# Start-up of the mix phase: placement of the raw time-mix weights, and the order of the first weight split, first transposes and bias products on the tensor and vector engines

A Trainium2 kernel in raw Bass, reviewed for correctness before it was run.

## The reference

~~~python
import numpy as np
import jax
import jax.numpy as jnp
def _softmax(x, axis=-1):
    return jax.nn.softmax(x, axis=axis)
def _gelu(x):
    return jax.nn.gelu(x, approximate=True)
def _silu(x):
    return jax.nn.silu(x)
def _sigmoid(x):
    return jax.nn.sigmoid(x)
def _layernorm(x, axis=-1, eps=1e-05):
    m = jnp.mean(x, axis=axis, keepdims=True)
    v = jnp.var(x, axis=axis, keepdims=True)
    return (x - m) / jnp.sqrt(v + eps)
def _scatter_add(tgt, idx, src, axis=0):
    return tgt.at[idx].add(src)
def _segment_sum(src, seg, n):
    return jax.ops.segment_sum(src, seg, n)
kernel_name = 'mk_seq_preln_d1_jaxref_r4_e4cb5b'
def setup_inputs(seed: int=0):
    np.random.seed(seed)
    _w = jnp.asarray
    def _L0_attn_setup():
        import jax, jax.numpy as jnp
        import numpy as np
        LN_EPS = 1e-05
        WKV_EPS = 1e-08
        def _layernorm(x, g, b):
            mu = jnp.mean(x, axis=-1, keepdims=True)
            var = jnp.mean((x - mu) ** 2, axis=-1, keepdims=True)
            return (x - mu) * jax.lax.rsqrt(var + LN_EPS) * g + b
        def _time_mix(xn, Wr, Ww, Wk, Wv, Wo, time_decay):
            r = jax.nn.sigmoid(jnp.einsum('bsd,ed->bse', xn, Wr))
            w = -jnp.exp(jnp.einsum('bsd,ed->bse', xn, Ww))
            k = jnp.einsum('bsd,ed->bse', xn, Wk)
            v = jnp.einsum('bsd,ed->bse', xn, Wv)
            ewk = jnp.exp(w + k)
            decay = jnp.exp(time_decay)
            def step(carry, inp):
                num, den = carry
                e, vt = inp
                num = decay * num + e * vt
                den = decay * den + e
                wkv = num / (den + WKV_EPS)
                return ((num, den), wkv)
            B, S, D = xn.shape
            init = (jnp.zeros((B, D), xn.dtype), jnp.zeros((B, D), xn.dtype))
            (num_f, den_f), wkv = jax.lax.scan(step, init, (jnp.swapaxes(ewk, 0, 1), jnp.swapaxes(v, 0, 1)))
            wkv = jnp.swapaxes(wkv, 0, 1)
            out = jnp.einsum('bsd,ed->bse', r * wkv, Wo)
            final_state = jnp.stack([num_f, den_f], axis=1)
            return (out, final_state)
        def _channel_mix(xn, Wkey, Wval, Wrec):
            k = jnp.einsum('bsd,fd->bsf', xn, Wkey)
            k = jnp.square(jax.nn.relu(k))
            v = jnp.einsum('bsf,df->bsd', k, Wval)
            r = jax.nn.sigmoid(jnp.einsum('bsd,ed->bse', xn, Wrec))
            return r * v
        def _reference_tuple_inner(x, ln1_g, ln1_b, ln2_g, ln2_b, Wr, Ww, Wk, Wv, Wo, time_decay, time_first, Wkey, Wval, Wrec):
            tm, new_state = _time_mix(_layernorm(x, ln1_g, ln1_b), Wr, Ww, Wk, Wv, Wo, time_decay)
            x = x + tm
            x = x + _channel_mix(_layernorm(x, ln2_g, ln2_b), Wkey, Wval, Wrec)
            return (x, new_state)
        key = jax.random.key(seed)
        ks = jax.random.split(key, 16)
        B, S, D, F = (4, 512, 256, 1024)
        xavier_d = float(np.sqrt(6.0 / (D + D)))
        xavier_df = float(np.sqrt(6.0 / (D + F)))
        u = lambda k, sh, s: jax.random.uniform(k, sh, jnp.float32, -s, s)
        return {'x': jax.random.normal(ks[0], (B, S, D), jnp.float32), 'ln1_g': jnp.ones((D,), jnp.float32), 'ln1_b': jnp.zeros((D,), jnp.float32), 'ln2_g': jnp.ones((D,), jnp.float32), 'ln2_b': jnp.zeros((D,), jnp.float32), 'Wr': u(ks[1], (D, D), xavier_d), 'Ww': u(ks[2], (D, D), xavier_d), 'Wk': u(ks[3], (D, D), xavier_d), 'Wv': u(ks[4], (D, D), xavier_d), 'Wo': u(ks[5], (D, D), xavier_d), 'time_decay': jax.random.uniform(ks[6], (D,), jnp.float32, -1.0, 0.0), 'time_first': jax.random.uniform(ks[7], (D,), jnp.float32, -1.0, 1.0), 'Wkey': u(ks[8], (F, D), xavier_df), 'Wval': u(ks[9], (D, F), xavier_df), 'Wrec': u(ks[10], (D, D), xavier_d)}
    _L0_attn_in = _L0_attn_setup()
    def _L0_ffn_setup():
        import jax, jax.numpy as jnp
        import numpy as np
        DMODEL = 256
        N_EXPERTS = 32
        EXPERT_SIZE = 128
        N_HEADS = 4
        WEIGHT_SCALE = 1.0
        key = jax.random.key(seed)
        k0, k1, k2, k3 = jax.random.split(key, 4)
        x = jax.random.normal(k0, (2, 512, DMODEL), dtype=jnp.float32)
        expert_sel = jax.random.normal(k1, (N_EXPERTS, DMODEL), dtype=jnp.float32) * DMODEL ** (-0.5)
        keys = jax.random.normal(k2, (N_EXPERTS, DMODEL, EXPERT_SIZE), dtype=jnp.float32) * DMODEL ** (-0.5)
        values = jax.random.normal(k3, (N_EXPERTS, EXPERT_SIZE, DMODEL), dtype=jnp.float32) * (N_EXPERTS * EXPERT_SIZE) ** (-0.5)
        return {'x': x, 'expert_sel': expert_sel, 'keys': keys, 'values': values}
    _L0_ffn_in = _L0_ffn_setup()
    _d = {'L0_attn_x': _L0_attn_in['x'], 'L0_attn_ln1_g': _L0_attn_in['ln1_g'], 'L0_attn_ln1_b': _L0_attn_in['ln1_b'], 'L0_attn_ln2_g': _L0_attn_in['ln2_g'], 'L0_attn_ln2_b': _L0_attn_in['ln2_b'], 'L0_attn_Wr': _L0_attn_in['Wr'], 'L0_attn_Ww': _L0_attn_in['Ww'], 'L0_attn_Wk': _L0_attn_in['Wk'], 'L0_attn_Wv': _L0_attn_in['Wv'], 'L0_attn_Wo': _L0_attn_in['Wo'], 'L0_attn_time_decay': _L0_attn_in['time_decay'], 'L0_attn_time_first': _L0_attn_in['time_first'], 'L0_attn_Wkey': _L0_attn_in['Wkey'], 'L0_attn_Wval': _L0_attn_in['Wval'], 'L0_attn_Wrec': _L0_attn_in['Wrec'], 'L0_ffn_expert_sel': _L0_ffn_in['expert_sel'], 'L0_ffn_keys': _L0_ffn_in['keys'], 'L0_ffn_values': _L0_ffn_in['values']}
    _x0 = _d['L0_attn_x']
    _d['L0_attn_x'] = jax.random.normal(jax.random.fold_in(jax.random.key(seed), 1), (8, 1024, 256), dtype=_x0.dtype)
    del _x0
    return _d
def reference(L0_attn_x, L0_attn_ln1_g, L0_attn_ln1_b, L0_attn_ln2_g, L0_attn_ln2_b, L0_attn_Wr, L0_attn_Ww, L0_attn_Wk, L0_attn_Wv, L0_attn_Wo, L0_attn_time_decay, L0_attn_time_first, L0_attn_Wkey, L0_attn_Wval, L0_attn_Wrec, L0_ffn_expert_sel, L0_ffn_keys, L0_ffn_values):
    def _L0_attn_ref(x, ln1_g, ln1_b, ln2_g, ln2_b, Wr, Ww, Wk, Wv, Wo, time_decay, time_first, Wkey, Wval, Wrec):
        import jax, jax.numpy as jnp
        import numpy as np
        LN_EPS = 1e-05
        WKV_EPS = 1e-08
        def _layernorm(x, g, b):
            mu = jnp.mean(x, axis=-1, keepdims=True)
            var = jnp.mean((x - mu) ** 2, axis=-1, keepdims=True)
            return (x - mu) * jax.lax.rsqrt(var + LN_EPS) * g + b
        def _time_mix(xn, Wr, Ww, Wk, Wv, Wo, time_decay):
            r = jax.nn.sigmoid(jnp.einsum('bsd,ed->bse', xn, Wr))
            w = -jnp.exp(jnp.einsum('bsd,ed->bse', xn, Ww))
            k = jnp.einsum('bsd,ed->bse', xn, Wk)
            v = jnp.einsum('bsd,ed->bse', xn, Wv)
            ewk = jnp.exp(w + k)
            decay = jnp.exp(time_decay)
            def step(carry, inp):
                num, den = carry
                e, vt = inp
                num = decay * num + e * vt
                den = decay * den + e
                wkv = num / (den + WKV_EPS)
                return ((num, den), wkv)
            B, S, D = xn.shape
            init = (jnp.zeros((B, D), xn.dtype), jnp.zeros((B, D), xn.dtype))
            (num_f, den_f), wkv = jax.lax.scan(step, init, (jnp.swapaxes(ewk, 0, 1), jnp.swapaxes(v, 0, 1)))
            wkv = jnp.swapaxes(wkv, 0, 1)
            out = jnp.einsum('bsd,ed->bse', r * wkv, Wo)
            final_state = jnp.stack([num_f, den_f], axis=1)
            return (out, final_state)
        def _channel_mix(xn, Wkey, Wval, Wrec):
            k = jnp.einsum('bsd,fd->bsf', xn, Wkey)
            k = jnp.square(jax.nn.relu(k))
            v = jnp.einsum('bsf,df->bsd', k, Wval)
            r = jax.nn.sigmoid(jnp.einsum('bsd,ed->bse', xn, Wrec))
            return r * v
        def _reference_tuple_inner(x, ln1_g, ln1_b, ln2_g, ln2_b, Wr, Ww, Wk, Wv, Wo, time_decay, time_first, Wkey, Wval, Wrec):
            tm, new_state = _time_mix(_layernorm(x, ln1_g, ln1_b), Wr, Ww, Wk, Wv, Wo, time_decay)
            x = x + tm
            x = x + _channel_mix(_layernorm(x, ln2_g, ln2_b), Wkey, Wval, Wrec)
            return (x, new_state)
        return _reference_tuple_inner(x, ln1_g, ln1_b, ln2_g, ln2_b, Wr, Ww, Wk, Wv, Wo, time_decay, time_first, Wkey, Wval, Wrec)[0]
    def _L0_ffn_ref(x, expert_sel, keys, values):
        import jax, jax.numpy as jnp
        import numpy as np
        DMODEL = 256
        N_EXPERTS = 32
        EXPERT_SIZE = 128
        N_HEADS = 4
        WEIGHT_SCALE = 1.0
        B, S, D = x.shape
        xt = x.reshape(-1, D)
        N = xt.shape[0]
        sel_logits = jnp.einsum('nd,ed->ne', xt, expert_sel)
        gates = jax.nn.sigmoid(sel_logits)
        sel_val, sel_idx = jax.lax.top_k(gates, N_HEADS)
        gate_full = jnp.zeros_like(gates).at[jnp.arange(N)[:, None], sel_idx].set(sel_val)
        scores = jax.nn.relu(jnp.einsum('nd,edf->nef', xt, keys))
        scores = scores * gate_full[:, :, None]
        out = jnp.einsum('nef,efv->nv', scores, values)
        return out.reshape(B, S, -1)
    x = L0_attn_x
    x = x + _L0_attn_ref(_layernorm(x, axis=-1), L0_attn_ln1_g, L0_attn_ln1_b, L0_attn_ln2_g, L0_attn_ln2_b, L0_attn_Wr, L0_attn_Ww, L0_attn_Wk, L0_attn_Wv, L0_attn_Wo, L0_attn_time_decay, L0_attn_time_first, L0_attn_Wkey, L0_attn_Wval, L0_attn_Wrec)
    x = x + _L0_ffn_ref(_layernorm(x, axis=-1), L0_ffn_expert_sel, L0_ffn_keys, L0_ffn_values)
    return x
_drawn_inputs = setup_inputs
def setup_inputs(seed=0):
    import zlib
    import numpy as np
    out = dict(_drawn_inputs(seed))
    spreads = {'L0_attn_ln1_g': (1.0, 0.2),
     'L0_attn_ln1_b': (0.0, 0.1),
     'L0_attn_ln2_g': (1.0, 0.2),
     'L0_attn_ln2_b': (0.0, 0.288)}
    factors = {}
    for name, (base, spread) in spreads.items():
        noise = np.random.default_rng([zlib.crc32(name.encode()), seed]).standard_normal(out[name].shape)
        drawn = base * np.exp(spread * noise) if base else spread * noise
        out[name] = jnp.asarray(drawn.astype(out[name].dtype))
    for name, factor in factors.items():
        out[name] = (out[name] * factor).astype(out[name].dtype)
    return out
~~~

## The kernel before

This version passed the check below.

Parts that the change does not touch are left out, as marked.

~~~python
from contextlib import ExitStack
import numpy as np
import concourse.bass as bass
from concourse import mybir
F32 = mybir.dt.float32
F32R = mybir.dt.float32r
BF16 = mybir.dt.bfloat16
U32 = mybir.dt.uint32
I32 = mybir.dt.int32
ALU = mybir.AluOpType
ACT = mybir.ActivationFunctionType
AX_X = mybir.AxisListType.X
P = 128
LN_EPS = 1e-5
WKV_EPS = 1e-8
B, S, D, F = 8, 1024, 256, 1024
E, DE, TOPK = 32, 128, 4
N = B * S
TILE = 512
NT = N // TILE
J = TILE // P
KD = D // P
KF = F // P
assert S == 2 * TILE and D == 256
ROW = D + TOPK
BLOCK = 256
SUB = BLOCK // P
MAIN = N - TILE
LIST = MAIN + BLOCK
OVERFLOW = E * LIST
EMPTY = OVERFLOW + TOPK * TILE
LIST_ROWS = EMPTY + BLOCK
assert (TOPK + 1) * (MAIN + 1) > N * TOPK
RING = 8
UNIT = P
UNITS = -(-((N * TOPK - E) // UNIT + E) // (SUB * RING)) * SUB * RING
NSTEPS = UNITS // SUB
NBLOCKS = UNITS
OUT_ROWS = N * TOPK
W = KD * DE + D
LOADS = 8
ROUND_FIRST, SPLIT_FIRST = 3, 4
FILLS = 4
RESID_PIECES = 4
RESID_PIECE = N // P // RESID_PIECES
PART = E // LOADS
SPACED = 2 * OUT_ROWS
C_IDENT, C_TRI, C_EXPERT, C_LIST, C_OUTROW, C_BLOCK = 0, 128, 256, 288, 320, 336
C_END = C_BLOCK + UNITS
# ... lines 50 to 53 left out
def program(nc, x, w_time, w_out, w_rec, w_key, w_val, ln_params, decay_in, sel_in, expert_in,
            consts_in, out, lists, expert_rows, residual):
    with ExitStack() as whole:
        def sem(name):
            return whole.enter_context(nc.semaphore(name))
        def keep(name, shape, dt=F32):
            return whole.enter_context(nc.sbuf_tensor(name, shape, dt))
        consts = keep("consts", [P, C_END])
        gates = keep("gates", [P, N // P, TOPK])
        list_end = keep("list_end", [P, E])
# ... lines 64 to 67 left out
        tri_bf = keep("tri_bf", [P, P], BF16)
        ident = consts[:, C_IDENT:C_IDENT + P]
        HALF = E * W * 4
        arena_at = -(-nc.sbuf_base // 32) * 32
        keep("arena", [P, 2, E * W])
        assert nc.sbuf_base == arena_at + 2 * HALF
        experts_w = nc.alloc_sbuf_tensor_at("experts_w", [P, 2, E, W], F32R, offset=arena_at)
        experts_raw = nc.alloc_sbuf_tensor_at("experts_raw", [P, E, W], F32, offset=arena_at + HALF)
        plan_expert = keep("plan_expert", [P, UNITS], I32)
        plan_row = keep("plan_row", [P, UNITS], I32)
        plan_mark = keep("plan_mark", [P, UNITS])
        fill_row = keep("fill_row", [P, E], I32)
        plan_ready = sem("plan_ready")
        with ExitStack() as mix:
            mix_phase(nc, mix, sem, locals())
        resid = nc.alloc_sbuf_tensor_at("resid", [P, N // P, D], F32, offset=arena_at)
        assert N // P * D * 4 <= HALF
        resid_loaded = [sem(f"resid_loaded_{h}") for h in ("first", "rest")]
        with ExitStack() as experts:
            expert_phase(nc, experts, sem, locals())
        with ExitStack() as combine:
            combine_phase(nc, combine, sem, locals())
def mix_phase(nc, mix, sem, g):
    x, out = g["x"], g["out"]
    consts, gates, list_end, zeros = g["consts"], g["gates"], g["list_end"], g["zeros"]
    count, full = g["count"], g["full"]
    ones_bf, tri_bf, ident = g["ones_bf"], g["tri_bf"], g["ident"]
    residual, lists = g["residual"], g["lists"]
    experts_w, experts_raw, plan_ready = g["experts_w"], g["experts_raw"], g["plan_ready"]
    plan_expert, plan_row, plan_mark, fill_row = (g[n] for n in ("plan_expert", "plan_row", "plan_mark",
                                                                 "fill_row"))
    def sb(name, shape, dt=F32):
        return mix.enter_context(nc.sbuf_tensor(name, shape, dt))
    taken = [0, 0]
    def shared(half, name, shape, dt=F32R):
        start = taken[half]
        taken[half] += int(np.prod(shape)) * 4
        assert taken[half] <= g["HALF"]
        return nc.alloc_sbuf_tensor_at(name, [P] + shape, dt, offset=g["arena_at"] + half * g["HALF"] + start)
    def parts(half, name, shape):
        hi = shared(half, f"{name}_hi", shape)
        start = taken[half]
        lo = shared(half, f"{name}_lo", shape)
        raw = nc.alloc_sbuf_tensor_at(f"{name}_raw", [P] + shape, F32,
                                      offset=g["arena_at"] + half * g["HALF"] + start)
        return hi, lo, raw
    LO_ROW, BIAS_ROWS = 32, P
    wt_hi, wt_lo, raw_t = parts(1, "wt", [4, KD, D])
    wo_hi, wo_lo, raw_o = parts(1, "wo", [KD, D])
    wk_hi, wk_lo, raw_k = parts(0, "wk", [KD, F])
    wv_hi, wv_lo, raw_v = parts(0, "wv", [KF, D])
    wr_hi, wr_lo = (sb(f"wr_{h}", [P, KD, D], F32R) for h in ("hi", "lo"))
    raw_r = nc.alloc_sbuf_tensor_at("wr_raw", [P, KD, D], F32, offset=g["arena_at"] + g["HALF"] - KD * D * 4)
    rec_bias = sb("rec_bias", [BIAS_ROWS, D], F32R)
    ones_rows = sb("ones_rows", [BIAS_ROWS, P], F32R)
    sel = sb("sel", [P, KD, E])
    decay = sb("decay", [P, KD])
    bias_t = sb("bias_t", [P, 8])
    bias_k = sb("bias_k", [P, KF])
    minus_half = sb("minus_half", [P, J])
    two_eps = sb("two_eps", [P, 1])
    rec_bias_raw = sb("rec_bias_raw", [BIAS_ROWS, D])
    bias_columns = sb("bias_columns", [P, KD, BIAS_ROWS])
    ones_f = sb("ones_f", [P, P])
    ln = sb("ln", [P, 4, KD])
    loaded = {n: sem(f"loaded_{n}") for n in "consts t k v o r ln decay sel".split()}
    bias_done = sem("bias_done")
    folded = sem("folded")
    split_hi = sem("split_hi")
    split_lo = sem("split_lo")
    split_rest = sem("split_rest")
    setup_v = sem("setup_v")
    KRING = 4
    x_sb = sb("x_sb", [P, 2, J, D])
    xn1 = shared(1, "xn1", [2, J, D], F32)
    ratio = sb("ratio", [P, 2, J])
    xn1t_hi, xn1t_lo = (shared(1, f"xn1t_{h}", [KD, TILE]) for h in ("hi", "lo"))
    th_r = shared(1, "th_r", [KD, TILE], F32)
    u = shared(1, "u", [KD, TILE], F32)
    den = shared(1, "den", [KD, TILE], F32)
    num = shared(1, "num", [KD, TILE], F32)
    carry = sb("carry", [P, 2, KD])
    y_hi, y_lo = (shared(1, f"y_{h}", [KD, TILE]) for h in ("hi", "lo"))
    xp = sb("xp", [P, 2, J, D])
    xn2 = shared(1, "xn2", [J, D], F32)
    xn2t_hi, xn2t_lo = (sb(f"xn2t_{h}", [P, KD, TILE], F32R) for h in ("hi", "lo"))
    kr = sb("kr", [P, KRING, TILE])
    ksq = sb("ksq", [P, KRING, TILE])
    k_hi, k_lo = (shared(0, f"k_{h}", [KF, TILE]) for h in ("hi", "lo"))
    th_c = sb("th_c", [P, J, D])
    rows = sb("rows", [P, 2, J, ROW])
# ... lines 159 to 191 left out
    ps = mix.enter_context(nc.psum_tensor("ps", [P, 8, 512], F32))
    TR, PR, VAL, MISC = 0, 2, 4, 6
    PLAN = PR
# ... lines 195 to 233 left out
    STEPS = NT + 3
    OUTPUTS_AT, RANKS_AT, ROUTE_AT = 4, 2, 5
# ... lines 236 to 257 left out
    with nc.Block() as block:
        @block.sync
        def _(sp):
            sp.dma_start(x_sb[:, 0], x[0:TILE, :].rearrange("(j p) d -> p j d", p=P)).then_inc(x_loaded[0], 16)
            for name, to, source in (("decay", decay[:], "decay_in"), ("ln", ln[:], "ln_params"),
                                     ("t", raw_t[:], "w_time"), ("consts", consts[:], "consts_in"),
                                     ("o", raw_o[:], "w_out"), ("k", raw_k[:], "w_key"),
                                     ("r", raw_r[:], "w_rec"), ("v", raw_v[:], "w_val"),
                                     ("sel", sel[:], "sel_in")):
                sp.dma_start(to, g[source]).then_inc(loaded[name], 16)
            sp.wait_ge(setup_v, 1)
            for row in range(OVERFLOW, LIST_ROWS, UNIT):
# ... lines 270 to 288 left out
            fill(sp, 0, E // 2)
            for stored in x1_stored:
                sp.wait_ge(stored, 16 * NT // 2)
        @block.tensor
        def _(pe):
            def transposes(dst, src, k, ready):
                for j in range(J):
                    mm = pe.transpose(ps[:, dst + k, j * P:(j + 1) * P], src[:, j, k * P:(k + 1) * P], ident)
                mm.then_inc(ready, 1)
            def passes(bank, w_parts, x_parts, n_k, ready):
                (w_hi, w_lo), (x_hi, x_lo) = w_parts, x_parts
                last = 3 * n_k - 1
                n = 0
                for k in range(n_k):
                    for w, m in ((w_hi, x_hi), (w_hi, x_lo), (w_lo, x_hi)):
                        mm = pe.matmul(bank, w(k), m(k), start=n == 0, stop=n == last)
                        n += 1
                mm.then_inc(ready, 1)
            def t1(tile, q):
                after(pe, xn1_ready, tile + 1)
                after(pe, xn2t_ready, 2 * tile - 2)
                after(pe, rank_used, tile - 3)
                after(pe, eg_exp, tile - 2)
                for k in range(KD):
                    transposes(TR, xn1[:, q], k, t1_ready)
            def step(t, p, pair):
                has_t, has_u, has_v, has_next, _ = stages(t)
                U, V = t - 1, t - 2
                opening, closing = (isinstance(t, int) and t == n for n in (NT - 1, NT))
                def second_transposes():
                    if has_u:
                        after(pe, xn2_ready, U + 1)
                        after(pe, rank_used, V)
                        for k in range(KD):
                            transposes(TR, xn2, k, t2_ready)
                if isinstance(t, int) and t == 0:
                    pe.wait_ge(loaded["ln"], 16)
                    pe.wait_ge(loaded["t"], 16)
                    for m in range(8):
                        for k in range(KD):
                            mm = pe.matmul(ps[:, MISC, m:m + 1], raw_t[:, m // 2, k, (m % 2) * P:(m % 2 + 1) * P],
                                           ln[:, 1, k:k + 1], start=k == 0, stop=k == KD - 1)
                    mm.then_inc(bias_done, 1)
                    pe.wait_ge(loaded["consts"], 16)
                    t1(t, 0)
                    pe.wait_ge(split_lo, 1)
                if has_t:
                    for m in range(8):
                        if m == 0:
                            after(pe, xn1t_ready, 2 * t + 2)
                            after(pe, kr_ready, KF * (t - 1) - 1)
                        elif m == 1:
                            after(pe, kr_ready, KF * (t - 1))
                        elif m in (2, 3):
                            pe.wait_ge(u_ready, 2 * t + m - 1)
                        elif m in (4, 5):
                            pe.wait_ge(thr_ready, 2 * t + m - 3)
                        elif m == 6:
                            second_transposes()
                            after(pe, cm_ready, t - 1)
                        c = slice((m % 2) * P, (m % 2 + 1) * P)
                        passes(ps[:, (PR if m < 6 else VAL) + m % 2, :],
                               (lambda k: wt_hi[:, m // 2, k, c], lambda k: wt_lo[:, m // 2, k, c]),
                               (lambda k: xn1t_hi[:, k, :], lambda k: xn1t_lo[:, k, :]), KD, proj_ready)
                elif has_u:
                    second_transposes()
                if isinstance(t, int) and t == 0:
                    pe.wait_ge(loaded["k"], 16)
                    for m in range(KF):
                        for k in range(KD):
                            pe.matmul(ps[:, MISC + 1, D + m:D + m + 1], raw_k[:, k, m * P:(m + 1) * P],
                                      ln[:, 3, k:k + 1], start=k == 0, stop=k == KD - 1)
                    pe.wait_ge(loaded["r"], 16)
                    for k in range(KD):
                        mm = pe.matmul(ps[0:BIAS_ROWS, MISC + 1, 0:D], bias_columns[:, k, :], raw_r[:, k, :],
                                       start=k == 0, stop=k == KD - 1)
                    mm.then_inc(bias_done, 1)
                def key(m):
                    if m == 0:
                        if isinstance(t, int) and U == 0:
                            pe.wait_ge(split_rest, 1)
                        pe.wait_ge(xn2t_ready, 2 * U + 2)
                    if m < 2:
                        if has_t:
# ... lines 373 to 394 left out
                if has_v:
# ... lines 396 to 398 left out
                    elif isinstance(t, int) and V == 0:
                        pe.wait_ge(loaded["sel"], 16)
                    for j in range(J):
                        for k in range(KD):
# ... lines 403 to 424 left out
                if has_next:
                    t1(t + 1, 1 - p)
                def ranks():
                    pe.wait_ge(mask_ready, V + 1)
# ... lines 429 to 442 left out
                def outputs():
                    if isinstance(t, int) and t == 0:
                        pe.wait_ge(split_lo, 2)
                    pe.wait_ge(y_ready, 2 * t + 2)
                    if has_u:
# ... lines 448 to 490 left out
        def _(act):
# ... lines 492 to 495 left out
            def ln_apply(n, dst, src, tile, ready):
                act.wait_ge(rs_ready[n], tile + 1)
                for j in range(J):
                    ins = act.activation(dst[:, j, 0:D], src[:, j, :], ACT.Identity, scale=rs[:, n, j:j + 1],
                                         bias=shift_n[:, n, j:j + 1])
                ins.then_inc(ready, 1)
            def step(t, p, pair):
                has_t, has_u, has_v, has_next, _ = stages(t)
                U, V = t - 1, t - 2
                last = isinstance(t, int) and V == NT - 1
                if isinstance(t, int) and t == 0:
                    act.wait_ge(loaded["decay"], 16)
                    act.activation(decay[:], decay[:], ACT.Exp)
                    act.wait_ge(loaded["ln"], 16)
                    act.wait_ge(loaded["t"], 16)
                    for k in range(KD):
                        ins = act.activation(wt_hi[:, :, k, :], raw_t[:, :, k, :], ACT.Identity,
                                             scale=ln[:, 0, k:k + 1])
                    ins.then_inc(split_hi, 1)
                    act.wait_ge(x_loaded[0], 16)
                    ln_apply(0, xn1[:, 0], x_sb[:, 0], t, xn1_ready)
                    hi1(t)
                    act.wait_ge(loaded["o"], 16)
                    act.activation(wo_hi[:], raw_o[:], ACT.Copy).then_inc(split_hi, 1)
                    act.wait_ge(setup_v, 4)
                if has_t:
# ... lines 522 to 593 left out
                if has_u:
# ... lines 595 to 597 left out
                    for h in range(2):
                        ins = act.activation(th_c[:, 2 * h:2 * h + 2, :],
                                             ps[:, MISC + h, :].rearrange("p (j d) -> p j d", j=2),
                                             ACT.Tanh, scale=0.5)
                    ins.then_inc(thc_ready, 1)
                if has_next:
                    hi1(t + 1)
# ... lines 605 to 617 left out
                if isinstance(t, int) and t == 0:
                    for n, (hi, raw) in enumerate(((wk_hi, raw_k), (wr_hi, raw_r), (wv_hi, raw_v))):
                        act.wait_ge(folded, n + 1)
                        act.activation(hi[:], raw[:], ACT.Copy).then_inc(split_hi, 1)
                if last:
                    round_experts(SPLIT_FIRST, LOADS)
# ... lines 624 to 632 left out
        def _(dve):
            def settled(s, n):
                settled_on(dve, s, n)
            def ln_stats(n, src, tile):
                after(dve, rs_ready[n], tile)
                for j in range(J):
                    ins = dve.bn_stats(stats[:, n, j, :], src[:, j, :])
                ins.then_inc(stats_ready[n], 1)
            def ln_aggr(n, tile):
                settled(stats_ready[n], tile + 1)
                for j in range(J):
                    ins = dve.bn_aggr(mv[:, n, j, :], stats[:, n, j, :])
                ins.then_inc(mv_ready[n], 1)
            def lo1(tile):
                for k in range(KD):
                    dve.wait_ge(hi1_ready, 2 * tile + k + 1)
                    dve.tensor_tensor(xn1t_lo[:, k, :], ps[:, TR + k, :], xn1t_hi[:, k, :].bitcast(F32),
                                      ALU.subtract).then_inc(xn1t_ready, 1)
            def split(hi, lo, raw, n):
                dve.wait_ge(split_hi, n + 1)
                dve.tensor_tensor(lo[:], raw[:], hi[:].bitcast(F32),
                                  ALU.subtract).then_inc(split_lo, 1)
            def split_experts(first, end):
                for n in range(first, end):
                    dve.wait_ge(experts_rounded, n + 1)
                    dve.tensor_tensor(experts_w[:, 1, part(n), :], experts_raw[:, part(n), :],
                                      experts_w[:, 0, part(n), :].bitcast(F32),
                                      ALU.subtract).then_inc(experts_split, 1)
            def first_norm_stats(tile, q):
                ln_stats(0, x_sb[:, q], tile)
                ln_aggr(0, tile)
            def step(t, p, pair):
                has_t, has_u, has_v, has_next, _ = stages(t)
                U, V = t - 1, t - 2
                opening, closing = (isinstance(t, int) and t == n for n in (NT - 1, NT))
                if isinstance(t, int) and t == 0:
                    dve.memset(minus_half[:], -0.5)
                    dve.memset(two_eps[:], 2.0 * WKV_EPS)
                    dve.memset(ones_f[:], 1.0)
                    dve.memset(zeros[:], 0.0).then_inc(setup_v, 1)
                    dve.wait_ge(x_loaded[0], 16)
                    first_norm_stats(t, 0)
                    dve.wait_ge(setup_v, 1)
                    dve.tensor_copy(ones_bf[:], ones_f[:])
                    dve.tensor_copy(ones_rows[:], ones_f[0:BIAS_ROWS, :])
                    dve.tensor_copy(bias_columns[:], zeros[:, 0:KD * BIAS_ROWS].rearrange("p (k h) -> p k h", k=KD)
                                    ).then_inc(setup_v, 1)
                    dve.wait_ge(bias_done, 1)
                    dve.wait_ge(loaded["ln"], 16)
                    dve.tensor_copy(bias_t[:], ps[:, MISC, 0:8]).then_inc(setup_v, 1)
                    dve.wait_ge(setup_v, 2)
                    for row in (0, LO_ROW):
                        dve.tensor_copy(bias_columns[:, :, row], ln[:, 3, :])
                    dve.wait_ge(setup_v, 3)
                    dve.tensor_scalar(bias_t[:, 2:4], bias_t[:, 2:4], 0.5, None, ALU.mult).then_inc(setup_v, 1)
                    dve.wait_ge(loaded["consts"], 16)
                    dve.tensor_copy(tri_bf[:], consts[:, C_TRI:C_TRI + P])
                    dve.tensor_copy(list_end[:], consts[:, C_LIST:C_LIST + E])
                    dve.tensor_copy(out_row[:], consts[:, C_OUTROW:C_OUTROW + J * TOPK]
                                    .rearrange("p (j k) -> p j k", j=J))
                    dve.wait_ge(split_hi, 1)
                    for k in range(KD):
                        ins = dve.scalar_tensor_tensor(wt_lo[:, :, k, :], raw_t[:, :, k, :], ln[:, 0, k:k + 1],
                                                       wt_hi[:, :, k, :].bitcast(F32), ALU.mult, ALU.subtract)
                    ins.then_inc(split_lo, 1)
                    lo1(t)
                    split(wo_hi, wo_lo, raw_o, 1)
                if has_u:
                    dve.wait_ge(o_ready, U + 1)
                    landed(dve, x1_stored, p, pair, 3)
                    after(dve, x3_ready, U - 1)
                    for j in range(J):
                        ins = dve.scalar_tensor_tensor(
                            xp[:, 1 - p, j, :], xn1[:, 1 - p, j, :], ratio[:, 1 - p, j:j + 1],
                            ps[:, MISC + j // 2, (j % 2) * D:(j % 2 + 1) * D], ALU.mult, ALU.add)
                    ins.then_inc(xp_ready, 1)
                    dve.wait_ge(xp_ready, U + 1)
                    ln_stats(1, xp[:, 1 - p], U)
                    ln_aggr(1, U)
                if closing:
                    route(t - 1, 1 - p, (t - 1) // 2, V - 1)
                    route_slots(t - 1, 1 - p, (t - 1) // 2, V - 1)
                if has_v:
                    dve.wait_ge(thc_ready, V + 1)
                    dve.wait_ge(val_ready, V + 1)
                    for h in range(2):
                        part = th_c[:, 2 * h:2 * h + 2, :].rearrange("p j d -> p (j d)")
                        ins = dve.scalar_tensor_tensor(part, part, 1.0, ps[:, VAL + h, :], ALU.add, ALU.mult)
                    ins.then_inc(cm_ready, 1)
                    dve.wait_ge(xx_ready, V + 1)
                    dve.wait_ge(cm_ready, V + 1)
                    dve.tensor_tensor(xp[:, p], xp[:, p], th_c[:], ALU.add).then_inc(x1_ready, 1)
                    dve.wait_ge(x1_ready, V + 1)
                    ln_stats(2, xp[:, p], V)
                    ln_aggr(2, V)
                if has_t:
                    for m in range(KD):
                        dve.wait_ge(u_ready, 2 * t + m + 1)
                        dve.wait_ge(proj_ready, 8 * t + m + 5)
                        dve.tensor_tensor(u[:, m, :], ps[:, PR + m, :], u[:, m, :],
                                          ALU.subtract).then_inc(ku_ready, 1)
                if has_u:
                    for k in range(KD):
                        dve.wait_ge(hi2_ready, 2 * U + k + 1)
                        dve.tensor_tensor(xn2t_lo[:, k, :], ps[:, TR + k, :], xn2t_hi[:, k, :].bitcast(F32),
                                          ALU.subtract).then_inc(xn2t_ready, 1)
                if has_t:
                    for m in range(KD):
# ... lines 741 to 747 left out
                def k_rest(m):
                    if has_u:
                        dve.wait_ge(ksq_ready, KF * U + m + 1)
                        dve.wait_ge(khi_ready, KF * U + m + 1)
                        dve.tensor_tensor(k_lo[:, m, :], ksq[:, m % KRING, :], k_hi[:, m, :].bitcast(F32),
                                          ALU.subtract).then_inc(klo_ready, 1)
                def scan(which, buf, m, before, ready):
                    if not has_t:
# ... lines 756 to 790 left out
                if has_next and not (isinstance(t, int) and t == 0):
                    lo1(t + 1)
                def y_low():
                    if has_t:
                        for m in range(KD):
                            dve.wait_ge(yhi_ready, 2 * t + m + 1)
                            dve.tensor_tensor(y_lo[:, m, :], th_r[:, m, :], y_hi[:, m, :].bitcast(F32),
                                              ALU.subtract).then_inc(y_ready, 1)
                for m in range(3 if opening else 4, KF):
                    if opening and m == 6:
# ... lines 801 to 808 left out
                if isinstance(t, int) and t == 0:
                    lo1(t + 1)
                if has_v and not opening and not closing:
                    route(t, p, pair, V)
                if not opening:
                    y_low()
                if isinstance(t, int) and t == 0:
# ... lines 816 to 819 left out
                    dve.tensor_tensor(rec_bias[lo_rows, :], rec_bias_raw[lo_rows, :],
                                      rec_bias[lo_rows, :].bitcast(F32), ALU.subtract)
                    for raw in (raw_k, raw_r):
                        for k in range(KD):
                            ins = dve.tensor_scalar(raw[:, k, :], raw[:, k, :], ln[:, 2, k:k + 1], None, ALU.mult)
                        ins.then_inc(folded, 1)
                    dve.wait_ge(loaded["v"], 16)
                    dve.tensor_scalar(raw_v[:], raw_v[:], 0.5, None, ALU.mult).then_inc(folded, 1)
                if has_v and not opening:
                    route_slots(t, p, pair, V)
            RS = 6
            def route(t, p, pair, V):
# ... lines 832 to 836 left out
                for j in range(J):
                    ins = dve.max(top8[:, j, :], gate[:, j, :])
                ins.then_inc(route_step, 1)
                settled(route_step, RS * V + 2)
                for j in range(J):
                    ins = dve.max_index(top8_at[:, j, :], top8[:, j, :], gate[:, j, :])
                ins.then_inc(route_step, 1)
                dve.tensor_copy(gates[:, bass.ds(V * J, J), :], top8[:, :, 0:TOPK])
                after_route(3)
# ... lines 846 to 853 left out
                dve.tensor_tensor(
                    chosen[:].rearrange("p (j k) e -> p j k e", j=J),
                    consts[:, C_EXPERT:C_EXPERT + E].unsqueeze(1).unsqueeze(1).broadcast_to([P, J, TOPK, E]),
                    expert[:].unsqueeze(3).broadcast_to([P, J, TOPK, E]),
                    ALU.is_equal).then_inc(route_step, 1)
# ... lines 859 to 877 left out
            def overflow():
                n = [0]
                def chained(ins):
                    n[0] += 1
                    ins.then_inc(over_step, 1)
                    dve.wait_ge(over_step, n[0])
                first = consts[:, C_LIST:C_LIST + E]
                dve.wait_ge(rank_used, NT)
                chained(dve.tensor_tensor(count[:], list_end[:], first, ALU.subtract))
                chained(dve.tensor_scalar(upto[:], count[:], float(MAIN), None, ALU.min))
                dve.tensor_tensor(fill_row[:], upto[:], first, ALU.add).then_inc(plan_counts, 1)
                chained(dve.tensor_scalar(full[:], count[:], float(MAIN), None, ALU.is_gt))
                chained(dve.tensor_tensor_scan(full_before[:], zeros[:, 0:E], full[:], 0.0, ALU.add, ALU.add))
                chained(dve.tensor_tensor(full_before[:], full_before[:], full[:], ALU.subtract))
                chained(dve.tensor_scalar(shift[:], full_before[:], float(TILE), float(OVERFLOW - MAIN),
                                          ALU.mult, ALU.add))
                chained(dve.tensor_tensor(shift[:], shift[:], first, ALU.subtract))
                dve.wait_ge(place_ready, NT)
                chained(dve.tensor_tensor(over[:], place[:], first.unsqueeze(1).broadcast_to([P, J, E]),
                                          ALU.subtract))
                chained(dve.tensor_scalar(over[:], over[:], float(MAIN), None, ALU.is_ge))
                chained(dve.tensor_tensor(over[:], over[:], shift[:].unsqueeze(1).broadcast_to([P, J, E]),
                                          ALU.mult))
                dve.tensor_tensor(place[:], place[:], over[:], ALU.add).then_inc(over_done, 1)
            def make_plan():
                n = [0]
                def chained(ins):
                    n[0] += 1
                    ins.then_inc(plan_step, 1)
                    dve.wait_ge(plan_step, n[0])
                dve.wait_ge(plan_counts, 1)
# ... lines 909 to 915 left out
                chained(dve.tensor_reduce(column[:], diag[:], AX_X, ALU.add))
                dve.tensor_scalar(passed[:], consts[0:E, C_BLOCK:C_END], column[:, 0:1], None, ALU.is_ge)
                dve.tensor_scalar(spread[:, 0, :], ones_bf[0:E, :], column[:, 1:2], None, ALU.mult)
                dve.tensor_scalar(spread[:, 1, :], ones_bf[0:E, :], column[:, 2:3], None,
                                  ALU.mult).then_inc(plan_counts, 1)
                dve.wait_ge(plan_counts, 3)
                dve.tensor_copy(pe_[:], ps[:, PLAN, 0:UNITS])
                dve.tensor_tensor(pb[:], consts[:, C_BLOCK:C_END], ps[:, PLAN + 1, 0:UNITS], ALU.subtract)
                chained(dve.tensor_copy(pf[:], ps[:, PLAN + 2, 0:UNITS]))
                chained(dve.tensor_scalar(plan_mark[:], pe_[:], 1.0, float(SPACED), ALU.add, ALU.mult))
                chained(dve.tensor_scalar(plan_expert[:], pe_[:], float(E - 1), None, ALU.min))
                chained(dve.tensor_scalar(pt[:], pe_[:], float(LIST), None, ALU.mult))
                chained(dve.scalar_tensor_tensor(pr[:], pb[:], float(UNIT), pt[:], ALU.mult, ALU.add))
                chained(dve.scalar_tensor_tensor(pt[:], pf[:], float(TILE), pt[:], ALU.mult, ALU.subtract))
                chained(dve.tensor_scalar(pt[:], pt[:], float(OVERFLOW - MAIN), None, ALU.add))
                chained(dve.scalar_tensor_tensor(pt[:], pb[:], float(MAIN // UNIT), pt[:], ALU.is_ge, ALU.mult))
# ... lines 932 to 941 left out
        def _(pool):
# ... lines 943 to 952 left out
            LN = 2
            L0 = 7
            def ln0_scale(tile, q):
# ... lines 956 to 974 left out
                pool.tensor_tensor(shift_n[:, 0, :], minus_mean[:, 0, :], rs[:, 0, :],
                                   ALU.mult).then_inc(rs_ready[0], 1)
            def split(n, hi, lo, raw):
                pool.wait_ge(split_hi, n + 3)
                pool.tensor_tensor(lo[:], raw[:], hi[:].bitcast(F32), ALU.subtract).then_inc(split_rest, 1)
            def scatter(t, q, first, last):
                if not stages(t)[4]:
# ... lines 982 to 990 left out
            def step(t, p, pair):
                has_t, has_u, has_v, has_next, _ = stages(t)
                U, V = t - 1, t - 2
# ... lines 994 to 1038 left out
def expert_phase(nc, scope, sem, g):
# ... lines 1040 to 1043 left out
    def sb(name, shape, dt=F32):
        return scope.enter_context(nc.sbuf_tensor(name, shape, dt))
# ... lines 1046 to 1048 left out
    SLOTS = RING // 2
    H_LAG, Y_LAG = 2, 4
    HBANKS, YBANKS = 2, 2
    keys = sb("keys", [P, SLOTS, SUB, 2, KD * DE], F32R)
    xr = sb("xr", [P, SLOTS, SUB, ROW])
    xt_hi, xt_lo = (sb(f"xt_{h}", [P, SLOTS, KD, BLOCK], F32R) for h in ("hi", "lo"))
    h_hi, h_lo = (sb(f"h_{h}", [P, SLOTS, BLOCK], F32R) for h in ("hi", "lo"))
    mark = sb("mark", [P, SUB, TOPK])
    dest = sb("dest", [P, RING, SUB], U32)
    y = sb("y", [P, RING, SUB, D])
    ps = scope.enter_context(nc.psum_tensor("ps2", [P, 8, 512], F32))
    XT, H, Y = 0, SLOTS, SLOTS + HBANKS
# ... lines 1061 to 1095 left out
    with nc.Block() as block:
# ... lines 1097 to 1178 left out
        def _(dve):
# ... lines 1180 to 1182 left out
            def step(i, r, ring):
                if enters(i):
# ... lines 1185 to 1192 left out
                    dve.tensor_tensor(mark[:], xr[:, q, :, D:ROW],
                                      plan_mark[:, bass.ds(i * SUB, SUB)].unsqueeze(2).broadcast_to([P, SUB, TOPK]),
                                      ALU.subtract).then_inc(mark_ready, 1)
                    dve.wait_ge(xhi_ready, i + 1)
                    dve.tensor_tensor(xt_lo[:, q].rearrange("p k b -> p (k b)"), ps[:, XT + q, :],
                                      xt_hi[:, q].rearrange("p k b -> p (k b)").bitcast(F32),
                                      ALU.subtract).then_inc(x_ready, 1)
                    if r < RING - 1:
                        load_expert(i + 1, r + 1)
                if lagging(i, H_LAG):
                    b, q = i - H_LAG, (r - H_LAG) % SLOTS
                    dve.wait_ge(hhi_ready, b + 1)
                    dve.scalar_tensor_tensor(h_lo[:, q, :], ps[:, H + q % HBANKS, 0:BLOCK], 0.0,
                                             h_hi[:, q, :].bitcast(F32), ALU.max, ALU.subtract
                                             ).then_inc(h_ready, 1)
                if enters(i):
# ... lines 1209 to 1224 left out
def combine_phase(nc, scope, sem, g):
    gates, expert_rows, resid, out = g["gates"], g["expert_rows"], g["resid"], g["out"]
    resid_loaded = g["resid_loaded"]
    GROUPS = 2
    STEPS = N // P // GROUPS
    DEPTH = 8
    ye = scope.enter_context(nc.sbuf_tensor("ye", [P, DEPTH, GROUPS, TOPK, D], F32))
# ... lines 1232 to 1234 left out
    ADDS = TOPK * GROUPS
# ... lines 1236 to 1276 left out
def kernel(**inputs):
# ... lines 1278 to 1280 left out
    def rows_first(w, k):
        return w.T.reshape(k, P, -1).transpose(1, 0, 2)
    consts = np.zeros((P, C_END), np.float32)
    p = np.arange(P)
    consts[:, C_IDENT:C_IDENT + P] = np.eye(P)
    consts[:, C_TRI:C_TRI + P] = p[:, None] < p[None, :]
    consts[:, C_EXPERT:C_EXPERT + E] = np.arange(E)
    consts[:, C_LIST:C_LIST + E] = np.arange(E) * LIST
    consts[:, C_OUTROW:C_OUTROW + J * TOPK] = ((np.arange(J)[None, :, None] * P + p[:, None, None]) * TOPK
                                              + np.arange(TOPK) + SPACED).reshape(P, -1)
    consts[:, C_BLOCK:C_END] = np.arange(NBLOCKS)
# ... lines 1292 to 1307 left out
    for name, v in laid.items():
        arrays[f"in_{name}"] = np.ascontiguousarray(v)
        args[name] = nc.dram_tensor(f"in_{name}", v.shape, mybir.dt.from_np(v.dtype), kind="ExternalInput").ap()
    args["out"] = nc.dram_tensor("out_dram", (N, D), F32, kind="ExternalOutput").ap()
    args["lists"] = nc.dram_tensor("lists", (LIST_ROWS, ROW), F32, kind="Internal").ap()
    args["expert_rows"] = nc.dram_tensor("expert_rows", (N * TOPK, D), F32, kind="Internal").ap()
    args["residual"] = nc.dram_tensor("residual", (N, D), F32, kind="Internal").ap()
# ... lines 1315 to 1318 left out
~~~

## The change

The start-up chain before the first projections is meant to be shorter. The raw time-mix weights get their own place in the still idle end of arena half 0, so `wt_lo` is no longer computed over the bytes that the bias matmuls read, and VectorE can form it without waiting for `bias_done`. TensorE issues the first tile's transposes after five of the eight bias columns, so ScalarE and VectorE can split `xn1t` while the remaining bias columns run. VectorE does the weight split and `lo1(t)` first and the bias bookkeeping afterwards.

~~~diff
--- before.py
+++ after.py
@@ -111,9 +111,11 @@
         raw = nc.alloc_sbuf_tensor_at(f"{name}_raw", [P] + shape, F32,
                                       offset=g["arena_at"] + half * g["HALF"] + start)
         return hi, lo, raw
     LO_ROW, BIAS_ROWS = 32, P
-    wt_hi, wt_lo, raw_t = parts(1, "wt", [4, KD, D])
+    wt_hi, wt_lo = (shared(1, f"wt_{h}", [4, KD, D]) for h in ("hi", "lo"))
+    raw_t = nc.alloc_sbuf_tensor_at("wt_raw", [P, 4, KD, D], F32,
+                                    offset=g["arena_at"] + g["HALF"] - 5 * KD * D * 4)
     wo_hi, wo_lo, raw_o = parts(1, "wo", [KD, D])
     wk_hi, wk_lo, raw_k = parts(0, "wk", [KD, F])
     wv_hi, wv_lo, raw_v = parts(0, "wv", [KF, D])
     wr_hi, wr_lo = (sb(f"wr_{h}", [P, KD, D], F32R) for h in ("hi", "lo"))
@@ -324,14 +326,15 @@
                 if isinstance(t, int) and t == 0:
                     pe.wait_ge(loaded["ln"], 16)
                     pe.wait_ge(loaded["t"], 16)
                     for m in range(8):
+                        if m == 5:
+                            pe.wait_ge(loaded["consts"], 16)
+                            t1(t, 0)
                         for k in range(KD):
                             mm = pe.matmul(ps[:, MISC, m:m + 1], raw_t[:, m // 2, k, (m % 2) * P:(m % 2 + 1) * P],
                                            ln[:, 1, k:k + 1], start=k == 0, stop=k == KD - 1)
                     mm.then_inc(bias_done, 1)
-                    pe.wait_ge(loaded["consts"], 16)
-                    t1(t, 0)
                     pe.wait_ge(split_lo, 1)
                 if has_t:
                     for m in range(8):
                         if m == 0:
@@ -676,10 +679,17 @@
                     dve.tensor_copy(ones_bf[:], ones_f[:])
                     dve.tensor_copy(ones_rows[:], ones_f[0:BIAS_ROWS, :])
                     dve.tensor_copy(bias_columns[:], zeros[:, 0:KD * BIAS_ROWS].rearrange("p (k h) -> p k h", k=KD)
                                     ).then_inc(setup_v, 1)
+                    dve.wait_ge(loaded["ln"], 16)
+                    dve.wait_ge(loaded["t"], 16)
+                    dve.wait_ge(split_hi, 1)
+                    for k in range(KD):
+                        ins = dve.scalar_tensor_tensor(wt_lo[:, :, k, :], raw_t[:, :, k, :], ln[:, 0, k:k + 1],
+                                                       wt_hi[:, :, k, :].bitcast(F32), ALU.mult, ALU.subtract)
+                    ins.then_inc(split_lo, 1)
+                    lo1(t)
                     dve.wait_ge(bias_done, 1)
-                    dve.wait_ge(loaded["ln"], 16)
                     dve.tensor_copy(bias_t[:], ps[:, MISC, 0:8]).then_inc(setup_v, 1)
                     dve.wait_ge(setup_v, 2)
                     for row in (0, LO_ROW):
                         dve.tensor_copy(bias_columns[:, :, row], ln[:, 3, :])
@@ -689,14 +699,8 @@
                     dve.tensor_copy(tri_bf[:], consts[:, C_TRI:C_TRI + P])
                     dve.tensor_copy(list_end[:], consts[:, C_LIST:C_LIST + E])
                     dve.tensor_copy(out_row[:], consts[:, C_OUTROW:C_OUTROW + J * TOPK]
                                     .rearrange("p (j k) -> p j k", j=J))
-                    dve.wait_ge(split_hi, 1)
-                    for k in range(KD):
-                        ins = dve.scalar_tensor_tensor(wt_lo[:, :, k, :], raw_t[:, :, k, :], ln[:, 0, k:k + 1],
-                                                       wt_hi[:, :, k, :].bitcast(F32), ALU.mult, ALU.subtract)
-                    ins.then_inc(split_lo, 1)
-                    lo1(t)
                     split(wo_hi, wo_lo, raw_o, 1)
                 if has_u:
                     dve.wait_ge(o_ready, U + 1)
                     landed(dve, x1_stored, p, pair, 3)
~~~

## The check

The check is the build for the chip, then a run in the instruction-level simulator with its race detector on. The run must end, and the outputs must be finite and agree with the reference within bounds. The ways it can end:

A. it passes
B. a data race: two accesses to the same memory (SBUF, PSUM or DRAM) that nothing orders, a PSUM bank conflict among them
C. a semaphore race: a wait that different increments can meet, or an increment or clear that is not ordered with a wait and can change what the wait sees
D. deadlock or hang: instructions wait on each other for ever, whether the build finds the cycle, the simulator stops, or the run times out
E. NaN or inf turns up in an output or on the way
F. wrong values: finite, but they differ from the reference by more than the check allows
G. a read of memory that was never written or still holds another tile's data, or an access out of bounds
H. the build refuses the kernel: no space, an operand or instruction that the hardware rules do not allow, or a check of the builder such as low-precision accumulation
I. the chip stops the program with an error

## The review, before the run

**New home of `raw_t`.**
- HALF is 32·512·4 = 65536 bytes per partition. Half 0 holds wk hi/lo and wv hi/lo (4 × 8192), then `k_hi` and `k_lo` (2 × 16384), so it is exactly full and `k_lo` is [49152, 65536).
- `raw_t` starts at 65536 − 5·2048 = 55296 and ends at 63488, where `raw_r` begins. It covers `k_lo` blocks m = 3..6 and overlaps neither `raw_r`, `raw_k` nor `raw_v`.
- In half 1, `wt_hi` and `wt_lo` keep their offsets, and the total is still 65536.

**Reuse of those bytes.** VectorE first writes `k_lo` in `k_rest` at step 1. Each earlier access to `raw_t` is ordered before that:
- The DMA, by `dve.wait_ge(loaded["t"], 16)`.
- ScalarE's read for `wt_hi`, by `dve.wait_ge(split_hi, 1)`.
- TensorE's bias reads, by `dve.wait_ge(bias_done, 1)`.
- VectorE's own read precedes it in program order, and also through `split_lo`, the projections and `ksq_ready`.

**The new `wt_lo` computation.** Its inputs are `raw_t`, `ln` and `wt_hi`, all waited for just above it. TensorE still reads it after `pe.wait_ge(split_lo, 1)`. The formula is unchanged and `raw_t` is never modified, so the bias products see the same numbers.

**Orderings that the old position of `split_lo` gave for free.** This deserves the least trust. Before, `split_lo` = 1 came after VectorE's row writes into `bias_columns` and its read of `ps[:, MISC, 0:8]`. Now it comes before both, and TensorE has no explicit wait for these row writes in front of the `bias_columns` matmuls.
- The replacement path is VectorE's rows, then the `bias_t` scaling that brings `setup_v` to 4, then `act.wait_ge(setup_v, 4)` ahead of ScalarE's projection work. That work produces `u_ready`, which TensorE awaits at m = 2, 3 with `pe.wait_ge(u_ready, 2 * t + m - 1)`. All of this precedes the `bias_columns` matmuls.
- Before the first `u_ready` wait, TensorE writes only PR banks 2 and 3 (m = 0, 1). Bank 6 is therefore not rewritten while `bias_t` is copied out.
- The producer of `u_ready` is in omitted lines. VectorE waits for it before reading `u`, and ScalarE is the natural writer, since the projection needs exp with `bias_t`.
- `tri_bf`, `list_end` and `out_row` are also written after `split_lo` = 1 now. Their uses belong to routing, from step 2 on.

**Deadlock.**
- VectorE waits in `lo1(t)` for `hi1_ready`, which needs t1, `xn1_ready`, `rs_ready[0]` and `mv_ready[0]`. The statistics are issued earlier by `first_norm_stats(t, 0)`.
- TensorE reaches t1 after five bias columns, needing only the ln, t and consts loads and `xn1_ready`. It then finishes m = 5..7 without a wait and increments `bias_done`, and only then waits for `split_lo`, already issued by VectorE ahead of `lo1`.
- ScalarE runs `ln_apply` and `hi1(t)` before its wait for `setup_v` 4.
- A cycle would need omitted GpSimd code that holds the first norm back until `setup_v` reaches 3 or 4. Its constant `minus_half` is written before increment 1, so this is unlikely.

**Semaphore counts.** `setup_v` is still 1, 2, 3, 4 in VectorE order. `split_lo` is 1 for wt and 2 for wo. `bias_done` reaches 2 only after `u_ready`, hence after VectorE has passed its wait for 1. The t1 counts are unchanged.

**PSUM.** The transposes go to banks 0 and 1 and the bias columns to bank 6. They are inserted between two closed accumulation groups, because the `if m == 5` stands before the k loop, so no start flag clears an open sum. ScalarE and VectorE read only banks 0 and 1 while m = 5..7 write bank 6.

**Build.** The offset is a multiple of 32, the name `wt_raw` stays unique, and overlapping placement is already used for `raw_r`. No space is added.

**Chances:** A 92, B 3, C 1, D 2, E 0.3, F 0.7, G 0.5, H 0.4, I 0.1.

Forecast: A.

## The result

The version passed the check. It also gave the right result on a Trainium2 chip.

## An earlier try

An earlier version of this change read memory that it had not written, or went out of bounds:

~~~text
RuntimeError: Attempt to read data for sbuf tensor wt_raw_53 (id: 23) accessed memory that's potentially conflicting with
  - wt_lo_52 (line 106, 
~~~

From that version to this one:

~~~diff
--- before.py
+++ after.py
@@ -106,19 +106,21 @@
         return nc.alloc_sbuf_tensor_at(name, [P] + shape, dt, offset=g["arena_at"] + half * g["HALF"] + start)
     def parts(half, name, shape):
         hi = shared(half, f"{name}_hi", shape)
         start = taken[half]
         lo = shared(half, f"{name}_lo", shape)
         raw = nc.alloc_sbuf_tensor_at(f"{name}_raw", [P] + shape, F32,
                                       offset=g["arena_at"] + half * g["HALF"] + start)
         return hi, lo, raw
     LO_ROW, BIAS_ROWS = 32, P
-    wt_hi, wt_lo, raw_t = parts(1, "wt", [4, KD, D])
+    wt_hi, wt_lo = (shared(1, f"wt_{h}", [4, KD, D]) for h in ("hi", "lo"))
+    raw_t = nc.alloc_sbuf_tensor_at("wt_raw", [P, 4, KD, D], F32,
+                                    offset=g["arena_at"] + g["HALF"] - 5 * KD * D * 4)
     wo_hi, wo_lo, raw_o = parts(1, "wo", [KD, D])
     wk_hi, wk_lo, raw_k = parts(0, "wk", [KD, F])
     wv_hi, wv_lo, raw_v = parts(0, "wv", [KF, D])
     wr_hi, wr_lo = (sb(f"wr_{h}", [P, KD, D], F32R) for h in ("hi", "lo"))
     raw_r = nc.alloc_sbuf_tensor_at("wr_raw", [P, KD, D], F32, offset=g["arena_at"] + g["HALF"] - KD * D * 4)
     rec_bias = sb("rec_bias", [BIAS_ROWS, D], F32R)
     ones_rows = sb("ones_rows", [BIAS_ROWS, P], F32R)
     sel = sb("sel", [P, KD, E])
     decay = sb("decay", [P, KD])
~~~

## Which parts matter

Each of these was run through the same check:

- the change without its part at lines 328 to 328 (from `for k in range(KD):`) of the kernel before: deadlocked ("DeadlockException: Deadlock detected! / simulate(): machine quiescent with 63 timeline(s) still parked — deadlock: /   core 0 I-110: parked on SemWait { wait: SyncWait { sync_type: semaphore, id: 196, ant_name: Some("xx_ready"), wait_mode: sem_ge_imm, wait_value: Some(1), wait_reg: None }, receive_overhead_ns: 0 }")
- the change without its part at lines 680 to 681 (from `dve.wait_ge(bias_done, 1)`) of the kernel before: deadlocked ("DeadlockException: Deadlock detected! / simulate(): machine quiescent with 62 timeline(s) still parked — deadlock: /   core 0 I-110: parked on SemWait { wait: SyncWait { sync_type: semaphore, id: 196, ant_name: Some("xx_ready"), wait_mode: sem_ge_imm, wait_value: Some(1), wait_reg: None }, receive_overhead_ns: 0 }")
- the change without its part at lines 693 to 698 (from `dve.wait_ge(split_hi, 1)`) of the kernel before: failed with a data race ("RaceCondition: Single-core race (core 0) / WRITE(wt_lo_52) without proper synchronization with prior op READ(wt_lo_52) which is PE instruction #27, but this WRITE is only synchronized with PE instructions through #24. / Prior Instruction I-455 :  PE Matmult out=[dt.float32@ps_set+1024:[[4096, 128], [1, 512]]] in=[dt.float32r@xn1t_hi_65_set:[[1024, 128], [1, 512]], dt.float32r@wt_lo_52_set:[[2048, 128], [1, 128]]] start_tensor_calc=False stop_tensor_calc=False tile_size=(128, 128) tile_position=(0, 0) ")

## Why

**The raw weights and `wt_lo` no longer share bytes.** Before the change, `parts(1, "wt", ...)` placed `wt_raw` on top of `wt_lo`. `dve.wait_ge(bias_done, 1)` kept VectorE from writing `wt_lo` until TensorE had finished its bias columns.

The change forms `wt_lo` ahead of that wait, so the bytes must differ. The earlier try decides this point: by the diff shown, it differs only in the placement, and it stopped with a read of `wt_raw_53` "potentially conflicting with" `wt_lo_52`. The printed message does not name the reading instruction. The likely readers are the bias columns m = 5..7, which stand behind the transposes and which nothing ordered before the `wt_lo` write.

**The new home.** The start is 65536 − 5·2048 = 55296 and the end is 63488, where `raw_r` begins. The range lies inside `k_lo` ([49152, 65536)), whose blocks m = 3..6 VectorE first writes at t = 1. By then it has passed the waits on `loaded["t"]`, `split_hi` ≥ 1 and `bias_done` ≥ 1, which cover the DMA, ScalarE's read and TensorE's reads. A factor of 4 in place of 5 would have put `raw_t` over `raw_r` (not run).

**The moved split must exist exactly once.**
- With the old copy left in as well, the tool reported WRITE(`wt_lo_52`) against a READ by PE instruction #27, synchronised only through #24. TensorE issues 10 matmuls for m = 0..4, 8 transposes and 6 matmuls for m = 5..7, which makes 24; the last increments `bias_done`. The first projection then runs `w_hi·x_hi`, `w_hi·x_lo`, `w_lo·x_hi`, so #27 is the first read of `wt_lo`. This fits the printed output at +1024, bank 2. The second write follows a release already given.
- With the new copy left out and the old one deleted, `lo1(t)` for tile 0 is gone. TensorE stands at `after(pe, xn1t_ready, 2 * t + 2)` before its first projection. VectorE's next `lo1` comes late in step 0, behind `dve.wait_ge(proj_ready, 8 * t + m + 5)`, whose increments stand behind TensorE's wait. The run deadlocked.

**The moved transposes.** With the insertion left out and the old call deleted, nothing issues `t1(t, 0)`. VectorE increments `split_lo`, then enters `lo1(t)` and waits for `hi1_ready`. TensorE passes `split_lo` ≥ 1 and waits for `xn1t_ready`, whose increments come after VectorE's wait. The next call, `t1(t + 1, 1 - p)`, stands later still. The run deadlocked. That `hi1` waits for `t1_ready` is inferred, since the body of `hi1` is omitted. Both deadlock messages name only a wait on `xx_ready`, not the cycle.

**Orders that an earlier `split_lo` no longer gives.** VectorE writes the `bias_columns` rows and reads `ps[:, MISC, 0:8]` after `split_lo` reaches 1.
- For the rows, the path is `setup_v` = 4, then `act.wait_ge(setup_v, 4)`, then `u_ready`, which TensorE awaits at m = 2, 3 before the `bias_columns` matmuls.
- For bank 6, all projections write banks 2 to 5. `outputs()` waits for `split_lo` ≥ 2 and `y_ready`, both incremented by VectorE after its copy.

**Not settled.** No run removes one of these paths, so the clean race detector supports them without showing which line carries each. The producer of `u_ready` is in omitted lines. No run shows whether the reorder saves time.

## On a chip

The result says that this version also gave the right result on a Trainium2 chip, so the pass leaves no known gap here; neither the number of chip runs nor any timing is shown. The Trainium skill's page "PSUM — Partial Sum Buffer" says that two engines on one bank and quadrant at once raise an error; in the code, TensorE's late bias columns use bank 6 while VectorE's `lo1(t)` reads banks 0 and 1.

## The review in hindsight

The forecast was right. Two steps decided it: the byte ranges ("starts at 65536 − 5·2048 = 55296 and ends at 63488") with the list of waits before `k_lo` is written, and the search for what the old position of `split_lo` had ordered besides `wt_lo`.

The count "`split_lo` is 1 for wt and 2 for wo" does not hold with both copies left in, though that run was stopped by the data race on `wt_lo`, not by the count. The deadlock trace covers the chain that the two half-moves cut.

The review gave least trust to the `bias_columns` order, while the earlier try failed over the shared bytes of `wt_raw` and `wt_lo`. It disposed of that overlap by placing `raw_t` in half 0 and noting that "`raw_t` is never modified", without working out what the same reorder would do in the old layout. Its bank 6 argument ("Before the first `u_ready` wait") rests on the omitted producer of `u_ready`. The stronger closure, that every projection uses banks 2 to 5 and `outputs()` waits for `split_lo` ≥ 2, was in the shown lines. Neither point changes the forecast.

## What to carry to other kernels

When a write moves ahead of a wait, list every reader that the wait covered, including readers through another tensor placed on the same bytes; here the reorder alone failed and separate placement made it pass. Treat a moved block as two edits: the old copy left in raced with a reader already released, and a lost block starved its waiters into a deadlock. A deadlock message may name only a distant waiter, so trace the missing increment in code order.
